# A change to a kernel

A Trainium2 kernel in raw Bass. Each change is traced through the code before it is run; then its result is given, and at the end why.

## The inputs

From the reference program:

~~~python
kernel_name = 'mk_flamingo_gated_d2_seqx_r4_1cf4bb'
~~~

The reference program's inputs, by name, type and shape:

~~~text
x: float32 [16, 256, 512]
ctx_1024: float32 [16, 256, 256]
mask_BxS2_bf1: bool [16, 256]
g_xattn: float32 [2]
g_ffn: float32 [2]
L0_xattn_Wq: float32 [512, 2048]
L0_xattn_Wk: float32 [256, 1024]
L0_xattn_Wv: float32 [256, 1024]
L0_xattn_Wo: float32 [2048, 512]
L0_ffn_router_logits: float32 [512, 8]
L0_ffn_gating_einsum: float32 [8, 2, 512, 512]
L0_ffn_linear: float32 [8, 512, 512]
L0_ffn_per_expert_scale: float32 [8]
L0_ffn_router_scale: float32 [512]
L1_xattn_Wq: float32 [512, 512]
L1_xattn_bq: float32 [512]
L1_xattn_Wk: float32 [256, 512]
L1_xattn_bk: float32 [512]
L1_xattn_Wv: float32 [256, 512]
L1_xattn_bv: float32 [512]
L1_xattn_Wkv_dca: float32 [256, 1024]
L1_xattn_bkv_dca: float32 [1024]
L1_xattn_qn_w: float32 [32]
L1_xattn_qn_b: float32 [32]
L1_xattn_kn_w: float32 [32]
L1_xattn_kn_b: float32 [32]
L1_xattn_kn_dca_w: float32 [32]
L1_xattn_kn_dca_b: float32 [32]
L1_xattn_Wo: float32 [512, 512]
L1_xattn_bo: float32 [512]
L1_ffn_proj1: float32 [2048, 512]
L1_ffn_proj1_bias: float32 [2048]
L1_ffn_proj2: float32 [512, 2048]
L1_ffn_proj2_bias: float32 [512]
L1_ffn_gate_w: float32 [512, 8]
~~~

## The kernel

This version passes the check below. Parts that the changes do not touch are left out, as marked.

~~~python
from contextlib import ExitStack
from dataclasses import dataclass
import numpy as np
import concourse.bass as bass
from concourse import mybir
F32, F32R, U8, U32, I32 = mybir.dt.float32, mybir.dt.float32r, mybir.dt.uint8, mybir.dt.uint32, mybir.dt.int32
ALU = mybir.AluOpType
ACT = mybir.ActivationFunctionType
AX = mybir.AxisListType
P = 128
B, S, D, DC = 16, 256, 512, 256
TOK = B * S
# ... lines 13 to 16 left out
NHEAD1, DCA = 16, 16
# ... lines 18 to 44 left out
def inverse_root(eng, ops, chain, at, var, eps, tmp, y, half=None):
# ... lines 46 to 52 left out
def gated_cross_attention_and_route(nc, x_in, x_half, x_out, xt_rows, ctx_rows, x_sorted, y_sorted, tile_table, weights, slots, listed, ctx_t, mask, gate, wq, wk, wv, wo,
                                    logits_w, router_scale, expert_scale, gate_ffn, identity, earlier, iotas, tag):
    HEADS = NHEAD0 // 2
    GROUPS = HEADS // 2
    TURNS = 2 * B
    PAIR = 2 * HEADS
    QW, KW = HEADS * DH0, GROUPS * DH0
    SCALE = 1.0 / float(np.sqrt(DH0))
    FC, CC = D // P, DC // P
    QT = S // P
    STAT_LINKS, TOP_LINKS, SHARE_LINKS, RUN_LINKS, PLACE_LINKS = 6, 4, 7, 2, 3
    used = []
    with ExitStack() as ctx:
        def sb(name, shape, dt=F32):
            return ctx.enter_context(nc.sbuf_tensor(tag + name, shape, dt))
        def bank(name):
            return ctx.enter_context(nc.psum_tensor(tag + name, [P, 512], F32))
# ... lines 70 to 93 left out
        k_hi, k_lo = sb("k_hi", [P, 2, GROUPS, S], F32R), sb("k_lo", [P, 2, GROUPS, S], F32R)
# ... lines 95 to 98 left out
        rsum = sb("rsum", [P, 2, 2])
# ... lines 100 to 102 left out
        ot_hi, ot_lo = sb("ot_hi", [P, 2, S], F32R), sb("ot_lo", [P, 2, S], F32R)
        taken = [0]
        def late(shape, dt=F32):
            size = int(np.prod(shape))
            flat = xn[:].rearrange("p t d -> p (t d)")[:, taken[0]:taken[0] + size]
            taken[0] += size
# ... lines 109 to 111 left out
        before, ones = late([P]), late([P])
# ... lines 113 to 128 left out
        sc = [bank("sc0"), bank("sc1")]
        ptb, avb = bank("ptb"), bank("avb")
# ... lines 131 to 139 left out
        s_ready, s_max, e_done, r_half, r_done, p_done = (
            sem("s_ready"), sem("s_max"), sem("e_done"), sem("r_half"), sem("r_done"), sem("p_done"))
        t_ready, pt_hid, pt_lod = sem("t_ready"), sem("pt_hid"), sem("pt_lod")
        av_ready, ot_hid, ot_lod = sem("av_ready"), sem("ot_hid"), sem("ot_lod")
# ... lines 144 to 152 left out
        def pieces_of(half):
            k0, q0, h0 = half * KW, half * QW, half * HEADS
            found = [(wk[:, :, k0:k0 + KW], wk_hi[:], wk_lo[:]), (wv[:, :, k0:k0 + KW], wv_hi[:], wv_lo[:])]
            for h in range(0, HEADS, 2):
                cols = slice(h * DH0, (h + 2) * DH0)
                found.append((wq[:, :, q0 + h * DH0:q0 + (h + 2) * DH0], wq_hi[:, :, cols], wq_lo[:, :, cols]))
# ... lines 159 to 164 left out
        ROOMS = ["r0", "r1", "r2", "xo0", "xo1", "xr0", "xr1", "r0", "r1", "r2"] + [f"r{n % 3}" for n in range(SET)]
# ... lines 166 to 169 left out
        def raw(n):
            a = pieces[n][0].shape[1]
            room, at = ROOMS[n][:-1], int(ROOMS[n][-1])
            rows = w_raw[:, at] if room == "r" else (xo_sb if room == "xo" else xr_sb)[:, at].rearrange("p t d -> p (t d)")
# ... lines 174 to 183 left out
        def at(f, of):
            reg, lo, hi = f
            v = of(lo)
            step = of(hi) - of(hi - 1) if hi > lo else 0
            assert all(of(k) == v + step * (k - lo) for k in range(lo, hi + 1))
            return reg * step + (v - step * lo) if step else v
        def same(f, of):
            found = {of(k) for k in range(f[1], f[2] + 1)}
# ... lines 192 to 205 left out
        def due(f, u, what):
            bb, r = divmod(u - WHEN[what], HEADS)
            return [bb] if r == 0 and same(f, lambda k: live(2 * k + bb, what)) else []
# ... lines 209 to 215 left out
        for step_no in range(FIRST, LAST):
            if 0 <= step_no + 1 < TURNS * HEADS:
                number[divmod(step_no + 1, HEADS)] = len(number)
                split_number[divmod(step_no + 1, HEADS)] = len(split_number)
            for use in SHARED + ROUTED:
                n, r = divmod(step_no - WHEN[use], HEADS)
# ... lines 222 to 230 left out
        def room(f, bb, use):
            return pj[same(f, lambda k: number[2 * k + bb, use] % 2)]
# ... lines 233 to 265 left out
        def item_psum(f, bb, use):
            b = room(f, bb, use)[:]
# ... lines 268 to 270 left out
        lg_out, rk_out = (avb[:, S + n * QT * E:S + (n + 1) * QT * E].rearrange("p (t e) -> p t e", e=E) for n in range(2))
        block = ctx.enter_context(nc.Block())
        @block.sync
        def _(sp):
# ... lines 275 to 281 left out
            def load_residual(f, bb):
                of = (x_in, x_half)[same(f, lambda k: (2 * k + bb) // B)]
                sp.dma_start(xr_sb[:, bb % 2], of[rows(f, bb), :].rearrange("(t p) d -> p t d", p=P)).then_inc(xr_loaded[bb % 2], 16)
# ... lines 285 to 353 left out
        def _(pe):
# ... lines 355 to 395 left out
            def query(f, u):
                bb, h = divmod(u, HEADS)
# ... lines 398 to 409 left out
            def scores(f, u):
                bb, h = divmod(u, HEADS)
                pe.wait_ge(pj_lod, split_made(f, bb, h))
                pe.wait_ge(s_max, count(f, u, 1))
                out = sc[u % 2][:].rearrange("p (t s) -> p t s", t=2)
                for t in range(2):
                    mm = three(out[:, t], q_hi[:, h % 2, t * P:(t + 1) * P], q_lo[:, h % 2, t * P:(t + 1) * P],
                               k_hi[:, bb % 2, h // 2], k_lo[:, bb % 2, h // 2], True, True)
                mm.then_inc(s_ready, 1)
            def turn_p(f, u):
# ... lines 420 to 425 left out
                mm.then_inc(t_ready, 1)
            def values(f, u):
                bb, h = divmod(u, HEADS)
# ... lines 429 to 432 left out
                for k in range(2):
                    mm = three(avb[:, 0:S], v_hi[:, bb % 2, k, g:g + DH0], v_lo[:, bb % 2, k, g:g + DH0],
                               pt_hi[:, u % 2, k], pt_lo[:, u % 2, k], k == 0, k == 1)
                mm.then_inc(av_ready, 1)
            def project(f, u):
                bb, h = divmod(u, HEADS)
# ... lines 439 to 443 left out
                for t in range(2):
                    mm = three(ob[t][:], ot_hi[:, u % 2, t * P:(t + 1) * P], ot_lo[:, u % 2, t * P:(t + 1) * P],
# ... lines 446 to 471 left out
            def step(f, u):
                if head(f, u + 1):
                    query(f, u + 1)
                if head(f, u):
                    scores(f, u)
# ... lines 477 to 502 left out
        def _(act):
# ... lines 504 to 507 left out
            def split(n):
# ... lines 509 to 519 left out
                nc.scalar.copy(pieces[n][1], raw(n)).then_inc(w_hid, 1)
            def high(f, bb, use):
# ... lines 522 to 524 left out
                nc.scalar.copy(item(bb, use)[0], item_psum(f, bb, use)).then_inc(pj_hid, 1)
            def step(f, u):
                if head(f, u - 3):
                    act.wait_ge(t_ready, count(f, u, -2))
                    nc.scalar.copy(pt_hi[:, (u - 3) % 2], ptb[:].rearrange("p (k s) -> p k s", k=2)).then_inc(pt_hid, 1)
                if head(f, u + 1):
                    high(f, (u + 1) // HEADS, (u + 1) % HEADS)
                if head(f, u):
                    act.wait_ge(s_max, count(f, u, 3))
                    for t in range(2):
                        e = nc.scalar.activation(prob[:, u % 4, t], prob[:, u % 4, t], ACT.Exp, bias=low_bias[:, u % 2, t:t + 1],
                                                 scale=-1.0, accum_out=rsum[:, u % 2, t:t + 1])
                    e.then_inc(e_done, 1)
                if head(f, u - 4):
                    act.wait_ge(av_ready, count(f, u, -3))
                    nc.scalar.copy(ot_hi[:, (u - 4) % 2], avb[:, 0:S]).then_inc(ot_hid, 1)
# ... lines 541 to 543 left out
                for j in range(2):
                    for bb in due(f, u, f"r{j}"):
                        act.wait_ge(pj_ready, made(f, bb, f"r{j}"))
                        nc.scalar.copy(xt1[:, 2 * j:2 * j + 2], item_psum(f, bb, f"r{j}")).then_inc(rt_done, 1)
                for bb in due(f, u, "hot"):
                    act.wait_ge(gap_done, turn(f, bb, 1 - B))
                    nc.scalar.activation(odds, gap, ACT.Exp).then_inc(odds_done, 1)
                for bb in due(f, u, "ctx"):
# ... lines 552 to 555 left out
                    nc.scalar.copy(ctx_hi, ctx_raw[:]).then_inc(c_hid, 1)
                for n in splits(f, u):
                    split(n)
                for to, first, steps in ((x_sorted, 1, FILL), (y_sorted, B // 2 + 1, FILL_LATER)):
                    if f[1] == first and f[2] > first and u in steps:
                        if u == min(steps):
                            act.wait_ge(blank_set, 1)
                        rows = bass.ds(at(f, lambda k: (len(steps) * (k - first) + steps.index(u)) * FILL_ROWS), FILL_ROWS)
# ... lines 564 to 612 left out
        def _(dve):
            def low(out, raw_in, hi):
                return nc.vector.tensor_tensor(out, raw_in, hi.bitcast(F32), ALU.subtract)
            for n, (what, more) in enumerate([(o_free, 2), (s_max, 2), (pt_lod, 1), (ot_lod, 1)]):
                nc.vector.memset(credit[:, n:n + 1], 0.0).then_inc(what, more)
            for bb in range(2):
                nc.vector.memset(rsum[:, bb], 1.0).then_inc(x_stored[bb], 16)
# ... lines 620 to 689 left out
            def share_of(f, bb):
# ... lines 691 to 699 left out
                cols = bass.ds(at(f, lambda k: (2 * k + bb - B) * 2 * QT), 2 * QT)
                then(V.tensor_scalar(weights[:, cols], share.rearrange("p t k -> p (t k)"), gate_t[:, 1:2], None, ALU.mult))
# ... lines 702 to 706 left out
            def place(f, bb):
# ... lines 708 to 715 left out
                cols = bass.ds(at(f, lambda k: (2 * k + bb - B) * 2 * QT), 2 * QT)
                V.tensor_copy(slots[:, cols], pos_f.rearrange("p t k -> p (t k)")).then_inc(place_link, 1)
# ... lines 718 to 723 left out
            def step(f, u):
# ... lines 725 to 729 left out
                if head(f, u):
# ... lines 731 to 733 left out
                    dve.wait_ge(s_ready, count(f, u, 1))
                    dve.nop(nofuse=True)
                    out = sc[u % 2][:].rearrange("p (t s) -> p t s", t=2)
# ... lines 737 to 740 left out
                if head(f, u - 1):
                    v = u - 1
                    dve.wait_ge(e_done, count(f, v, 1))
                    nc.vector.tensor_scalar(rsafe[:, v % 2], rsum[:, v % 2], TINY, None, ALU.max).then_inc(r_half, 1)
                    dve.wait_ge(r_half, count(f, v, 1))
                    nc.vector.reciprocal(rinv[:, v % 2], rsafe[:, v % 2]).then_inc(r_done, 1)
                if head(f, u - 4):
                    dve.wait_ge(ot_hid, count(f, u, -3))
# ... lines 749 to 752 left out
                if head(f, u - 4):
                    low(ot_lo[:, (u - 4) % 2], avb[:, 0:S], ot_hi[:, (u - 4) % 2]).then_inc(ot_lod, 1)
# ... lines 755 to 853 left out
def experts(nc, x_sorted, listed, tile_table, w_gate, w_out, y_sorted, identity, ident, raw_in, raw_out, in_hi, in_lo, dca_hi, dca_lo, after, tag):
    FC, HC, TT = D // P, H0 // P, TILE // P
# ... lines 856 to 858 left out
    with ExitStack() as ctx:
        def sb(name, shape, dt=F32):
            return ctx.enter_context(nc.sbuf_tensor(tag + name, shape, dt))
        def bank(name):
            return ctx.enter_context(nc.psum_tensor(tag + name, [P, 512], F32))
# ... lines 864 to 882 left out
        t_ready, xt_hid, xt_lod = sem("t_ready"), sem("xt_hid"), sem("xt_lod")
# ... lines 884 to 893 left out
        def _(sp):
# ... lines 895 to 905 left out
            def fetch(n, b):
# ... lines 907 to 912 left out
                if not (isinstance(n, int) and n == 1):
                    sp.wait_ge(t_ready, 2 * n - 2)
# ... lines 915 to 920 left out
            first = bass.ds(0, 1)
            load_in(0, first)
            sp.dma_start(table[:], tile_table.rearrange("t c -> (t c)").unsqueeze(0)).then_inc(tab_loaded, 16)
            sp.dma_start(ident[:], identity).then_inc(id_loaded, 16)
            load_out(0, first)
# ... lines 926 to 935 left out
            for n, (name, source) in enumerate((("wkv", after.wkv), ("wd", after.wd))):
# ... lines 937 to 939 left out
            for n, (name, source) in enumerate((("wq", after.wq), ("wo", after.wo))):
# ... lines 941 to 976 left out
        def _(pe):
# ... lines 978 to 981 left out
            def turn(n, b, count):
                pe.wait_ge(x_loaded[b], 16 * count)
                for j in range(2):
# ... lines 985 to 989 left out
                    mm.then_inc(t_ready, 1)
# ... lines 991 to 1032 left out
        def _(act):
            def in_high(n, b, q, count):
                act.wait_ge(in_loaded[b], 16 * count)
                nc.scalar.copy(in_hi[:, b, q], raw_in[:, b, q]).then_inc(in_hid, 1)
            def out_high(n, b, q, count):
                act.wait_ge(out_loaded[b], 16 * count)
                nc.scalar.copy(wo_hi[:, b, q], raw_out[:, b, q]).then_inc(out_hid, 1)
            def turned(n, b):
                for j in range(2):
                    act.wait_ge(t_ready, 2 * n + j + 1)
                    nc.scalar.copy(xt_hi[:, b, 2 * j:2 * j + 2], tb[j][:].rearrange("p (c s) -> p c s", c=2)).then_inc(xt_hid, 1)
            def after_high(name, made):
                act.wait_ge(after_centered, made)
                nc.scalar.copy(after.hi(in_hi)[name], raw[name]).then_inc(after_hid, 1)
# ... lines 1047 to 1062 left out
            def rows_of_y(n, b, count):
                act.wait_ge(y_ready, n + 3)
                act.wait_ge(y_stored[b], 16 * count)
                for t in range(TT):
                    y = nc.scalar.copy(y_sb[:, b, t], ob[t][:])
# ... lines 1068 to 1083 left out
            nc.scalar.copy(dca_hi[:], raw["dca"]).then_inc(dca_hid, 1)
# ... lines 1085 to 1088 left out
        def _(dve):
# ... lines 1090 to 1110 left out
            def head_means(name, n):
                of = raw[name][:, :, 0:D].rearrange("p a (h c) -> p a h c", h=NHEAD1)
                m = col_mean[:, 0:of.shape[1]]
# ... lines 1114 to 1116 left out
                V.tensor_reduce(m, of, AX.X, ALU.add).then_inc(after_meaned, 1)
                dve.wait_ge(after_meaned, 2 * n + 1)
                V.tensor_scalar(m, m, -float(NHEAD1) / D, None, ALU.mult).then_inc(after_meaned, 1)
            def center(name, n):
                of = raw[name][:, :, 0:D].rearrange("p a (h c) -> p a h c", h=NHEAD1)
                m = col_mean[:, 0:of.shape[1]]
                dve.wait_ge(after_meaned, 2 * n + 2)
                V.tensor_tensor(of, of, m.unsqueeze(3).to_broadcast([P, of.shape[1], NHEAD1, D // NHEAD1]), ALU.add).then_inc(after_centered, 1)
# ... lines 1125 to 1137 left out
            def center_bias(rows, n):
                m = col_mean[:, 0:rows.shape[1]]
                of = rows.rearrange("p a (h c) -> p a h c", h=NHEAD1)
                V.tensor_reduce(m, of, AX.X, ALU.add).then_inc(after_meaned, 1)
# ... lines 1142 to 1144 left out
                V.tensor_tensor(of, of, m.unsqueeze(3).to_broadcast([P, rows.shape[1], NHEAD1, D // NHEAD1]), ALU.add).then_inc(bias_done, 1)
# ... lines 1146 to 1161 left out
            for n, name in enumerate(("wkv", "wd")):
# ... lines 1163 to 1174 left out
            for n, rows in enumerate((raw["bd"][:, 0:1], raw["bkv"][:, :, 0], raw["bq"].unsqueeze(1))):
                center_bias(rows, 3 + n)
    clear(nc, used)
class Ahead:
    def __init__(self, b1, gate, first, b1_sb, gate_t, raw_in, in_hi, in_lo):
        self.b1, self.gate, self.first, self.b1_sb, self.gate_t = b1, gate, first, b1_sb, gate_t
# ... lines 1181 to 1185 left out
def gated_normed_attention(nc, x_in, y_sorted, weights, slots, x_out, ctx_rows, dca_hi, dca_lo, kv_dca, gate, ln_cols, ident, raw_in, raw_out, in_hi, in_lo, after, ahead, tag):
    FC, CC, HD = D // P, DC // P, D // NHEAD1
    SCALE = HD ** -0.5
    HG = P // HD
    GROUPS = NHEAD1 // HG
    PAIRS = 2 * GROUPS
    LOOP = 2 * PAIRS
# ... lines 1193 to 1195 left out
    with ExitStack() as ctx:
        def sb(name, shape, dt=F32):
            return ctx.enter_context(nc.sbuf_tensor(tag + name, shape, dt))
        def bank(name):
            return ctx.enter_context(nc.psum_tensor(tag + name, [P, 512], F32))
# ... lines 1201 to 1206 left out
        ln_sb = sb("ln_sb", [P, 6])
# ... lines 1208 to 1220 left out
        qk = sb("qk", [P, 2, 2 * S])
        prob = raw_in[:, 0].rearrange("p u (h t s) -> p u h t s", h=2, t=2)
        nmax = sb("nmax", [P, 2, 2, 4])
        rsum, rinv = sb("rsum", [P, 4, 2, 4]), sb("rinv", [P, 4, 2, 4])
        pt = sb("pt", [P, 2, HG, 2, S])
        ot_hi, ot_lo = sb("ot_hi", [P, 2, GROUPS, S], F32R), sb("ot_lo", [P, 2, GROUPS, S], F32R)
# ... lines 1227 to 1230 left out
        sc = ctx.enter_context(nc.psum_tensor(tag + "sc", [P, 2, 2, 512], F32))
        pj = [bank("pj0"), bank("pj1")]
        ptb, avb = bank("ptb"), bank("avb")
# ... lines 1234 to 1239 left out
        kinds = ("q0", "q1", "v0", "v1", "o0", "o1", "k0", "k1", "x0", "x1", "qk")
        ready, taken = {k: sem(k + "_ready") for k in kinds}, {k: sem(k + "_taken") for k in kinds}
# ... lines 1242 to 1244 left out
        s_ready, s_max, s_bias, d_done, d_summed, e_done, r_done, p_done = (
            sem("s_ready"), sem("s_max"), sem("s_bias"), sem("d_done"), sem("d_summed"), sem("e_done"), sem("r_done"), sem("p_done"))
        t_ready, pt_done, av_ready, ot_hid, ot_lod = sem("t_ready"), sem("pt_done"), sem("av_ready"), sem("ot_hid"), sem("ot_lod")
# ... lines 1248 to 1250 left out
        consts = [(ln_sb[:], ln_cols), (gate_t[:], gate), (ahead.gate_t, ahead.gate), (ahead.b1_sb, ahead.b1)]
# ... lines 1252 to 1276 left out
        for g in range(GROUPS):
            plan(2 * g - 3, "scale", g)
            plan(2 * g - 2, "qk", g)
# ... lines 1280 to 1285 left out
        def due(i, u, what):
            found = [(u - x[0], x[1:]) for x in WHEN[what] if (u - x[0]) % PAIRS == 0]
            return [(n // PAIRS,) + x for n, x in found if live(i, n // PAIRS)]
        def pair(i, u):
            return not isinstance(i, int) or 0 <= LOOP * i + u < B * PAIRS
# ... lines 1291 to 1293 left out
        def room(use):
            return pj[ORDER.index(use) % 2]
# ... lines 1296 to 1303 left out
        def all_steps(eng, step):
            for u in range(FIRST, AHEAD):
                step(0, u)
            for i in range(B // 2 - 2):
                for u in range(AHEAD, AHEAD + LOOP):
                    step(i, u)
            for u in range(AHEAD, LAST + 1 - LOOP * (B // 2 - 2)):
                step(B // 2 - 2, u)
        def root_step(ops, n, chain, at, var, scale, eps, w, t, y):
            if n == 0:
                op = ops.tensor_scalar(w, var, 0.5 * scale, 0.5 * eps, ALU.mult, ALU.add)
# ... lines 1315 to 1325 left out
        def _(sp):
            def load_x(b):
                sp.dma_start(x2[:, b % 2], x_in[b * S:(b + 1) * S, :].rearrange("(t p) d -> p t d", p=P)).then_inc(x_loaded[b % 2], 16)
            def load_ctx(b):
                sp.dma_start(ctx2[:, b % 2, :, :, DCA:].bitcast(F32), ctx_rows[b, :, :, :, DCA:]).then_inc(ctx_loaded[b % 2], 16)
            def load_dca(b):
                sp.dma_start(bkv_sb[0:DCA, 0], kv_dca[b * DCA:(b + 1) * DCA, :].rearrange("p (n d) -> p n d", n=2)).then_inc(dca_loaded, 16)
# ... lines 1333 to 1343 left out
            sp.wait_ge(taken["v0"], 1)
            load_dca(1)
            keep_dca(1)
            for b in range(2, B):
                sp.wait_ge(taken["v0"], b - 1)
# ... lines 1349 to 1351 left out
                sp.wait_ge(taken["v0"], b)
                if b == P // DCA:
# ... lines 1354 to 1356 left out
            sp.dma_start(ff_raw[0], ahead.first[0]).then_inc(ff_loaded[0], 16)
            sp.wait_ge(ready["qk"], GROUPS * (B - 1))
# ... lines 1359 to 1362 left out
            sp.dma_start(ff_raw[1], ahead.first[1]).then_inc(ff_loaded[1], 16)
        @block.tensor
        def _(pe):
# ... lines 1366 to 1369 left out
            def wait_room(i, bb, use):
# ... lines 1371 to 1374 left out
                if name[0:2] == "qk":
                    pe.wait_ge(taken["qk"], GROUPS * (2 * i + was) + int(name[2]) + 1)
                else:
                    pe.wait_ge(taken[name], 2 * i + was + 1)
            def last_out(i, bb, use, groups):
                out, t = last_room[use][:], int(use[1]) * P
                pe.wait_ge(ot_lod, GROUPS * (B - 1) + groups[-1] + 2)
                if groups[0] == 0:
                    pe.wait_ge(taken["o1"], B - 1)
                    pe.wait_ge(taken["qk"], GROUPS * B)
                for g in groups:
                    mm = three(out, ot_hi[:, bb % 2, g, t:t + P], ot_lo[:, bb % 2, g, t:t + P], wo_hi[:, g], wo_lo[:, g], g == 0, g == GROUPS - 1)
                if groups[-1] == GROUPS - 1:
                    mm.then_inc(ready[use], 1)
            def unit(i, bb, use, half):
                b = 2 * i + bb
                if use[0] == "o" and b == B - 1:
                    return
                out, t = room(use)[:], int(use[1]) * P
                if half == 0:
                    wait_room(i, bb, use)
                if use[0] == "q":
                    if half == 0:
                        pe.wait_ge(taken["x1"], b + 1)
                    for c in range(half * FC // 2, (half + 1) * FC // 2):
                        mm = three(out, xt_hi[:, c, t:t + P], xt_lo[:, c, t:t + P], wq_hi[:, c], wq_lo[:, c], c == 0, c == FC - 1)
                    last = half == 1
                elif use[0] == "o":
                    if half == 0:
                        pe.wait_ge(ot_lod, GROUPS * (b + 1) + 1)
                    for g in range(half * GROUPS // 2, (half + 1) * GROUPS // 2):
                        mm = three(out, ot_hi[:, bb % 2, g, t:t + P], ot_lo[:, bb % 2, g, t:t + P], wo_hi[:, g], wo_lo[:, g], g == 0, g == GROUPS - 1)
                    last = half == 1
                else:
                    w = slice(0, D) if use[0] == "k" else slice(D, 2 * D)
                    if use == "k0":
                        pe.wait_ge(ctx_loaded[bb % 2], 16 * (b // 2) + 16)
                        if b == 0:
                            pe.wait_ge(zeroed, 1)
                    for c in range(CC):
                        mm = three(out, ctx2[:, bb % 2, 0, c, t:t + P], ctx2[:, bb % 2, 1, c, t:t + P], wkv_hi[:, c, w], wkv_lo[:, c, w], c == 0, c == CC - 1)
                    last = True
                if last:
                    mm.then_inc(ready[use], 1)
            def turn_x(i, bb):
                pe.wait_ge(sum_done, 4 * (2 * i + bb) + 4)
                for j, use in enumerate(("x0", "x1")):
                    wait_room(i, bb, use)
                    out = room(use)[:].rearrange("p (c s) -> p c s", c=2)
                    for c in range(2):
                        for t in range(2):
                            mm = nc.tensor.transpose(out[:, c, t * P:(t + 1) * P], x2[:, bb % 2, t, (2 * j + c) * P:(2 * j + c + 1) * P], ident[:])
                    mm.then_inc(ready[use], 1)
            def turn_qk(i, bb, g):
                pe.wait_ge(scaled, GROUPS * (2 * i + bb) + g + 1)
                wait_room(i, bb, f"qk{g}")
                out = room(f"qk{g}")
# ... lines 1432 to 1448 stand in the diff
                pe.wait_ge(pt_done, head + 1)
                out = ptb[:].rearrange("p (k s) -> p k s", k=2)
                for k in range(2):
                    for t in range(2):
                        mm = nc.tensor.transpose(out[:, k, t * P:(t + 1) * P], prob[:, n % 4, j, t, k * P:(k + 1) * P], ident[:])
                mm.then_inc(t_ready, 1)
            def values(i, g):
                group = 2 * GROUPS * i + g
                bb, at = divmod(g, GROUPS)
                pe.wait_ge(pt_done, HG * group + HG + 1)
                pe.wait_ge(ot_lod, group + 1)
                if at == 0:
                    pe.wait_ge(taken["v0"], 2 * i + bb + 1)
                    pe.wait_ge(taken["v1"], 2 * i + bb + 1)
                for k in range(2):
                    for j in range(HG):
                        h = at * HG + j
                        mm = nc.tensor.matmul(avb[j * HD:(j + 1) * HD, 0:S], v[:, bb % 2, k, h * HD:(h + 1) * HD], pt[:, g % 2, j, k], start=k == 0, stop=k == 1)
                mm.then_inc(av_ready, 1)
            def project_dca(m):
                for n in range(2):
                    for c in range(CC):
                        mm = three(sc[:, m, n], dca_hi[:, c, m * P:(m + 1) * P], dca_lo[:, c, m * P:(m + 1) * P],
                                   wd_hi[:, c, n * D:(n + 1) * D], wd_lo[:, c, n * D:(n + 1) * D], c == 0, c == CC - 1)
                    mm.then_inc(dca_ready, 1)
            def turn_ahead(m):
                pe.wait_ge(ff_xn, 1)
                pe.wait_ge(e_done, B * PAIRS + m + 1)
                for j in range(2):
                    c = 2 * m + j
                    for t in range(4):
                        mm = nc.tensor.transpose(sc[:, m, j, t * P:(t + 1) * P], ahead.xn[:, t, c * P:(c + 1) * P], ident[:])
                    mm.then_inc(ff_turned, 1)
            project_dca(0)
# ... lines 1483 to 1490 stand in the diff
                    if past == 3:
                        for use in ("o0", "o1"):
                            last_out(i, u // PAIRS - 1, use, [GROUPS - 1])
                if past == 0:
                    turn_ahead(0)
                if pair(i, u - 2):
                    turn_p(i, u - 2, 0)
                if past == 0:
                    last_out(i, (u - 2) // PAIRS, "o0", [0, 1])
                if past == 1:
                    turn_ahead(1)
                if past == 2:
                    last_out(i, u // PAIRS - 1, "o0", [2])
                for bb, use, half in due(i, u, "early"):
# ... lines 1505 to 1510 stand in the diff
                    last_out(i, (u - 2) // PAIRS, "o1", [0, 1])
                if past == 2:
                    last_out(i, u // PAIRS - 1, "o1", [2])
                for bb, use, half in due(i, u, "late"):
                    unit(i, bb, use, half)
                for bb, in due(i, u, "turn"):
                    turn_x(i, bb)
                if u == -5:
                    project_dca(1)
            all_steps(pe, step)
        @block.scalar
        def _(act):
            act.wait_ge(c_loaded, 16 * len(consts))
            nc.scalar.activation(gate_t[:], gate_t[:], ACT.Tanh).then_inc(gate_done, 1)
            nc.scalar.activation(ahead.gate_t, ahead.gate_t, ACT.Tanh)
            def split_ahead(n, half):
                rows = slice(2 * half, 2 * half + 2)
                act.wait_ge(ff_loaded[n], 16)
                act.wait_ge(ready["v0"], B)
                nc.scalar.copy(ahead.first_hi[n][:, rows], ff_raw[n][:, rows]).then_inc(ff_hid, 1)
# ... lines 1531 to 1546 stand in the diff
                    for m in range(2):
                        act.wait_ge(dca_kept[m], 16)
                nc.scalar.copy(pt[:, n // 2 % 2, 2 * (n % 2) + j], ptb[:].rearrange("p (k s) -> p k s", k=2)).then_inc(pt_done, 1)
            def step(i, u):
                if u == -4:
                    act.wait_ge(ln_scaled, 1)
                for bb, half in due(i, u, "square"):
                    b = 2 * i + bb
# ... lines 1555 to 1576 stand in the diff
                        nc.scalar.copy(xt_hi[:, 2 * j:2 * j + 2], room(use)[:].rearrange("p (c s) -> p c s", c=2)).then_inc(xt_hid, 1)
                past = LOOP * i + u - (B * PAIRS - 1)
                if past in (-9, -8):
                    split_ahead(0, past + 9)
                if past in (-5, -4):
                    split_ahead(1, past + 5)
                if past in (0, 1):
                    for c in range(2 * past, 2 * past + 2):
                        turned_ahead(c)
                for bb, t in due(i, u, "store"):
                    b = 2 * i + bb
                    act.wait_ge(taken[f"o{t}"], b + 1)
                    act.dma_start(x_out[bass.ds(b * S + t * P, P), :], x_sb[:, bb % 2, t]).then_inc(x_stored[bb % 2], 16)
            all_steps(act, step)
            for bb in range(2):
                act.wait_ge(x_stored[bb], 16 * B + 32)
        @block.gpsimd
        def _(pool):
            T = nc.gpsimd.tensor_tensor
            nc.gpsimd.memset(power[:], -0.5).then_inc(power_set, 1)
            def gather(i, bb, n):
                b = 2 * i + bb
                if n == 0 and b:
                    pool.wait_ge(y_used, b)
                    pool.nop(nofuse=True)
                pool.indirect_dma_start(out=y_sb[:, n // 2, n % 2], out_offset=None, in_=y_sorted,
                                        in_offset=bass.IndirectOffsetOnAxis(ap=slots[:, 4 * b + n:4 * b + n + 1], axis=0)).then_inc(y_loaded[n], 16)
            for n in range(4):
                gather(0, 0, n)
            def step(i, u):
                for bb, n in due(i, u, "gather"):
                    gather(i, bb, n)
                if u == -2:
                    pool.wait_ge(bias_done, 1)
                if pair(i, u - 1):
                    n = u - 1
                    pool.wait_ge(r_done, LOOP * i + n + 1)
                    p, r = prob[:, n % 4], rinv[:, n % 4]
                    T(p[:, :, :, 0:DCA], p[:, :, :, 0:DCA], r[:, 0].rearrange("p (h t) -> p h t", h=2).unsqueeze(3).to_broadcast([P, 2, 2, DCA]), ALU.mult)
                    for j in range(2):
                        T(p[:, j, :, DCA:], p[:, j, :, DCA:], r[:, 1, 2 * j:2 * j + 2].unsqueeze(2).to_broadcast([P, 2, S - DCA]), ALU.mult).then_inc(p_done, 1)
                for bb, in due(i, u, "root"):
                    b = 2 * i + bb
                    pool.wait_ge(stat_done, 2 * b + 2)
                    if b == 0:
                        pool.wait_ge(power_set, 1)
                    nc.gpsimd.tensor_scalar(var[:], mv[:, :, 1], LN_EPS, None, ALU.add).then_inc(var_done, 1)
                    pool.wait_ge(var_done, b + 1)
                    T(rstd[:], var[:], power[:, 0:2], ALU.pow).then_inc(root_done, 1)
                for bb, g in due(i, u, "scale"):
                    pool.wait_ge(head_done, ROOT * (2 * i + bb + 1))
                    x = nrm[:, bb % 2, :, g * P:(g + 1) * P].rearrange("p r (h c) -> p r h c", h=HG)
                    r = hrstd[:, bb % 2].rearrange("p (r h) -> p r h", r=4)[:, :, g * HG:(g + 1) * HG].unsqueeze(3).to_broadcast([P, 4, HG, HD])
                    T(x, x, r, ALU.mult).then_inc(scaled, 1)
                if LOOP * i + u - (B * PAIRS - 1) == -4:
# ... lines 1632 to 1645 left out
        def _(dve):
# ... lines 1647 to 1649 left out
            V.memset(ctx2[:, :, :, :, 0:DCA].bitcast(F32), 0.0).then_inc(zeroed, 1)
            V.memset(credit[:, 0:1], 0.0).then_inc(x_stored[0], 32)
            V.memset(credit[:, 1:2], 0.0).then_inc(x_stored[1], 32)
            V.memset(credit[:, 2:3], 0.0).then_inc(e_done, 2)
# ... lines 1654 to 1656 left out
            def prepare_keys():
                for n in range(2):
                    dve.wait_ge(dca_ready, n + 1)
                    l = V.tensor_tensor(bkv_sb[0:DCA, 0, n], sc[0:DCA, 0, n], bd_sb[0:DCA, n], ALU.add)
                l.then_inc(dca_first, 1)
            def prepare_queries():
                dve.wait_ge(c_loaded, 16 * len(consts))
                V.tensor_scalar(ln_sb[:, 0:2], ln_sb[:, 0:2], SCALE, None, ALU.mult).then_inc(ln_scaled, 1)
                dve.wait_ge(gate_done, 1)
                V.tensor_scalar(bo_sb, bo_sb, gate_t[:, 0:1], None, ALU.mult).then_inc(bias_done, 1)
            def take_dca(m):
                for n in range(2):
                    dve.wait_ge(dca_ready, 2 * m + n + 1)
                    V.tensor_tensor(dca_sb[:, m, n], sc[:, m, n], bd_sb[:, n], ALU.add).then_inc(dca_taken, 1)
# ... lines 1671 to 1693 left out
            def links(i, u, at):
                for n, part in [(n, x) for x in range(3) for n in due(i, u - x, "head")]:
# ... lines 1696 to 1704 left out
                    root_step(V, k, head_done, 0, hsum[:], 1.0 / HD, HEAD_EPS, hroot[0][:], hroot[1][:], hrstd[:, bb % 2])
            def take(i, bb, use):
                b, t = 2 * i + bb, int(use[1])
                dve.wait_ge(ready[use], b + 1)
                if use[0] == "q":
                    if t == 0:
                        dve.wait_ge(root_done, b + 1)
                    op = V.scalar_tensor_tensor(nrm[:, bb % 2, t], room(use)[:], rstd[:, t:t + 1], bq_sb, ALU.mult, ALU.add)
                elif use[0] == "k":
# ... lines 1714 to 1718 left out
                    op = V.tensor_tensor(nrm[:, bb % 2, 2 + t], room(use)[:], bkv_sb[:, t, 0], ALU.add)
                elif use[0] == "v":
                    op = V.tensor_tensor(v[:, bb % 2, t], room(use)[:], bkv_sb[:, t, 1], ALU.add)
                else:
                    dve.wait_ge(res_done, 2 * b + t + 1)
                    op = V.scalar_tensor_tensor(x_sb[:, bb % 2, t], (last_room[use] if b == B - 1 else room(use))[:], gate_t[:, 0:1], x_sb[:, bb % 2, t], ALU.mult, ALU.add)
                op.then_inc(taken[use], 1)
            def low_ahead(n, half):
                rows = slice(2 * half, 2 * half + 2)
                dve.wait_ge(ff_hid, 2 * n + half + 1)
                low(ahead.first_lo[n][:, rows], ff_raw[n][:, rows], ahead.first_hi[n][:, rows]).then_inc(ff_lod, 1)
            def normalize_ahead(part):
# ... lines 1731 to 1743 left out
                    V.tensor_scalar(ff_var[:], ff_mv[:, :, 1], LN_EPS, None, ALU.add).then_inc(ff_stat, 1)
                else:
                    dve.wait_ge(ff_root, 1)
                    dve.wait_ge(ready["qk"], GROUPS * B)
                    for t in range(4):
                        l = V.tensor_scalar(ahead.xn[:, t], x[:, t], ff_mv[:, t, 0:1], ff_rstd[:, t:t + 1], ALU.subtract, ALU.mult)
                    l.then_inc(ff_xn, 1)
            def turned_low_ahead(c):
                dve.wait_ge(ff_xt_hid, c + 1)
                low(ahead.xt_lo[:, c], sc[:, c // 2, c % 2], ahead.xt_hi[:, c]).then_inc(ff_lod, 1)
            def step(i, u):
                if u == FIRST:
                    prepare_keys()
                    take(0, 0, "k0")
                for bb, use in due(i, u, "take"):
                    if not (use == "q0" or use == "k0" and 2 * i + bb == 0):
                        take(i, bb, use)
                links(i, u, 0)
                for bb, use in due(i, u, "take"):
                    if use == "q0":
                        take(i, bb, use)
                if pair(i, u - 1):
                    n = u - 1
                    dve.wait_ge(d_done, LOOP * i + n + 1)
                    V.tensor_reduce(rsum[:, n % 4, 0], prob[:, n % 4, :, :, 0:DCA].rearrange("p h t s -> p (h t) s"), AX.X, ALU.add).then_inc(d_summed, 1)
                for bb, in due(i, u - 1, "turn"):
                    b = 2 * i + bb
                    for j, use in enumerate(("x0", "x1")):
                        dve.wait_ge(xt_hid, 2 * b + j + 1)
                        low(xt_lo[:, 2 * j:2 * j + 2], room(use)[:].rearrange("p (c s) -> p c s", c=2), xt_hi[:, 2 * j:2 * j + 2]).then_inc(taken[use], 1)
                for bb, half in due(i, u, "hsum"):
                    b = 2 * i + bb
                    dve.wait_ge(sq_done, 2 * b + 2 - half)
                    V.tensor_reduce(hsum[:, half * 2 * NHEAD1:(half + 1) * 2 * NHEAD1], sq[:].rearrange("p r (h c) -> p (r h) c", h=NHEAD1),
                                    AX.X, ALU.add).then_inc(hsum_done, 1)
                for bb, in due(i, u, "stats"):
                    statistics(i, bb)
                links(i, u, 1)
                if pair(i, u - 1):
                    dve.wait_ge(e_done, LOOP * i + n + 3)
                    dve.wait_ge(d_summed, LOOP * i + n + 1)
                    V.reciprocal(rinv[:, n % 4], rsum[:, n % 4]).then_inc(r_done, 1)
                for bb, in due(i, u, "stats"):
                    aggregate(i, bb)
                links(i, u, 2)
                if pair(i, u + 1):
                    n = u + 1
                    N = LOOP * i + n
                    dve.wait_ge(s_ready, N + 1)
                    s = sc[:, n % 2].rearrange("p h (t s) -> p (h t) s", t=2)
# ... lines 1794 to 1799 stand in the diff
                for bb, k, t in due(i, u, "sum"):
                    add_expert(i, bb, k, t)
                if u == -8:
                    prepare_queries()
                links(i, u, 4)
                if u % 2 == 0 and pair(i, u - 4):
                    g = (u - 4) // 2
                    dve.wait_ge(ot_hid, 2 * GROUPS * i + g + 1)
                    low(ot_lo[:, g // GROUPS % 2, g % GROUPS], avb[:, 0:S], ot_hi[:, g // GROUPS % 2, g % GROUPS]).then_inc(ot_lod, 1)
                for bb, use in due(i, u, "take_late"):
                    take(i, bb, use)
                if u in (-7, -3):
                    take_dca((u + 7) // 4)
                links(i, u, 5)
                past = LOOP * i + u - (B * PAIRS - 1)
                if past in (-8, -7):
                    low_ahead(0, past + 8)
                if past in (-6, -5):
                    normalize_ahead(past + 6)
                if past in (-4, -3):
                    low_ahead(1, past + 4)
                if past == -2:
                    normalize_ahead(2)
                if past in (1, 2):
                    for c in range(2 * past - 2, 2 * past):
                        turned_low_ahead(c)
            all_steps(dve, step)
    clear(nc, used)
def feed_forward(nc, x_in, x_out, w1, w2, b2, ident, raw_in, in_hi, in_lo, dca_hi, dca_lo, ahead, tag):
    CH = 512
    FC, TC, HC = D // P, CH // P, H1 // P
    CHUNKS = TOK // CH
    used = []
    with ExitStack() as ctx:
        def sb(name, shape, dt=F32):
            return ctx.enter_context(nc.sbuf_tensor(tag + name, shape, dt))
        def bank(name):
            return ctx.enter_context(nc.psum_tensor(tag + name, [P, 512], F32))
        def sem(name):
            used.append(nc.alloc_semaphore(tag + name))
            return used[-1]
        STEPS = 4
        PIECES = 2 * HC // STEPS
        own_hi, own_lo = sb("own_hi", [P, PIECES - 3, STEPS, D], F32R), sb("own_lo", [P, PIECES - 3, STEPS, D], F32R)
        w_hi, w_lo = ([*first, ahead.third(w)] + [own[:, n] for n in range(PIECES - 3)]
                      for first, w, own in ((ahead.first_hi, in_hi, own_hi), (ahead.first_lo, in_lo, own_lo)))
        b1_sb, b2_sb, gate_t = ahead.b1_sb, sb("b2_sb", [P, D]), ahead.gate_t
        x_sb = [ahead.x_first, raw_in[:, 0, :, 0:D]]
        xn, raw_sb = ahead.xn, raw_in[:, 0, :, D:2 * D]
# ... lines 1849 to 1861 left out
        xn_done, t_ready, xt_hid, xt_lod = sem("xn_done"), sem("t_ready"), sem("xt_hid"), sem("xt_lod")
# ... lines 1863 to 1904 left out
        def _(pe):
# ... lines 1906 to 1909 left out
            def turn(n, c):
# ... lines 1911 to 1914 left out
                mm.then_inc(t_ready, 1)
            def hidden(n, b, j):
# ... lines 1917 to 1919 left out
                of, cols = 2 * (j // STEPS), slice(j % STEPS * P, (j % STEPS + 1) * P)
                for c in range(FC):
                    mm = three(hb[j % 2][:], w_hi[of][:, c, cols], w_lo[of][:, c, cols], xt_hi[b][:, c], xt_lo[b][:, c], c == 0, c == FC - 1)
                mm.then_inc(h_ready, 1)
            def out(n, j):
                pe.wait_ge(h_lod, HC * n + j + 3)
                of, at = 2 * (j // STEPS) + 1, j % STEPS
                for t in range(TC):
                    if j == 0:
                        pe.wait_ge(o_done, TC * n + t + 1)
                    mm = three(ob[t][:], h_hi[j % 2][:, t * P:(t + 1) * P], h_lo[j % 2][:, t * P:(t + 1) * P], w_hi[of][:, at], w_lo[of][:, at], j == 0, j == HC - 1)
# ... lines 1931 to 1949 left out
        def _(act):
            def split(n):
                act.wait_ge(w_loaded[n % 4], 16 * ((n - 2) // 4 + 1))
                nc.scalar.copy(w_hi[n], raw(n)).then_inc(w_hid, 1)
            def turned(n, b, c):
                act.wait_ge(t_ready, FC * (n - 1) + c + 1)
                nc.scalar.copy(xt_hi[b][:, c], tb[c % 2][:]).then_inc(xt_hid, 1)
            def chunk(i, b, last, is_first=False):
                n = 2 * i + b
                for j in range(HC):
                    act.wait_ge(h_ready, HC * n + j + 1)
                    act.wait_ge(h_lod, HC * n + j + 1)
                    nc.scalar.activation(h_f[:, j % 2], hb[j % 2][:], ACT.Gelu, bias=b1_sb[:, j:j + 1]).then_inc(gelu_done, 1)
                    act.wait_ge(gelu_done, HC * n + j + 3)
                    nc.scalar.copy(h_hi[j % 2], h_f[:, j % 2]).then_inc(h_hid, 1)
# ... lines 1965 to 2066 left out
def program(nc, a, out):
# ... lines 2068 to 2073 left out
    kv_dca = dram("kv_dca", [B * DCA, 2 * D])
# ... lines 2075 to 2077 left out
    with ExitStack() as ctx:
# ... lines 2079 to 2084 left out
        after = After(by_row(a["wq1"]), by_row(a["wkv1"]), by_row(a["wkv_dca"]), by_row(a["wo1"]), a["bq1"], a["bkv1"], a["bkv_dca"], a["bo1"], a["dca_t"])
        ident = ctx.enter_context(nc.sbuf_tensor("ident", [P, P], F32))
        raw_in = ctx.enter_context(nc.sbuf_tensor("raw_in", [P, 2, D // P, 2 * H0], F32))
        in_hi, in_lo = (ctx.enter_context(nc.sbuf_tensor(name, [P, 2, D // P, 2 * H0], F32R)) for name in ("in_hi", "in_lo"))
        dca_hi, dca_lo = (ctx.enter_context(nc.sbuf_tensor(name, [P, DC // P, B * DCA], F32R)) for name in ("dca_hi", "dca_lo"))
# ... lines 2090 to 2097 left out
def kernel(**inputs):
# ... lines 2099 to 2108 left out
    keys = np.r_[S - DCA:S, 0:S - DCA]
# ... lines 2110 to 2114 left out
    arrays = {
        "x": i["x"].reshape(TOK, D), "ctx_t": i["ctx_1024"][:, keys].swapaxes(1, 2),
        "dca_t": i["ctx_1024"][:, keys[0:DCA]].reshape(B * DCA, DC // P, P).transpose(2, 1, 0),
# ... lines 2118 to 2136 left out
~~~

## The check

Each version is built for the chip and then run in the instruction-level simulator with its race detector on. The run must end, and the outputs must be finite and agree with the reference within bounds. A version can fail by a data race, a semaphore race, a deadlock, NaN or inf, wrong values, a read of memory that it has not written, or a refusal by the build. The simulator fills memory that was never written with NaN and refuses most reads of bytes that still belong to an earlier tile. The race detector takes semaphore waits and drains, with what follows from them, as order. Queue order serves between TensorE's matmuls and transposes, except in the row-tile case below; on another engine it does not order a compute instruction's write after an earlier compute instruction's read, whatever the distance. It also counts as data races, when nothing orders them, two engines on one PSUM bank and 32-partition quadrant, reads included; two matmuls from different row tiles of one tiling mode into one bank and quadrant; and two Pool instructions in which different Q7 cores both read or both write the same 16 partitions, the cores being counted from each operand's start partition. A wait on an engine's compute instruction covers its earlier compute instructions. Most reads of SBUF or PSUM bytes last written under another tensor's name are refused, padding included.

## Change 1, to the kernel above

~~~diff
--- before.py
+++ after.py
@@ -1432,17 +1432,15 @@
                 for r in range(4):
                     mm = nc.tensor.transpose(out[:, r * P:(r + 1) * P], nrm[:, bb % 2, r, g * P:(g + 1) * P], ident[:])
                 mm.then_inc(ready["qk"], 1)
-            def scores(i, n):
-                g, first = divmod(n, 2)
-                if first == 0:
-                    pe.wait_ge(taken["qk"], 2 * GROUPS * i + g + 1)
-                pe.wait_ge(e_done, LOOP * i + n + 1)
+            def scores(i, g):
+                pe.wait_ge(taken["qk"], 2 * GROUPS * i + g + 1)
+                pe.wait_ge(e_done, LOOP * i + 2 * g + 2)
                 for t in range(2):
-                    for j in range(2):
-                        at = (2 * first + j) * HD
-                        mm = nc.tensor.matmul(sc[:, n % 2, j, t * S:(t + 1) * S], qk[at:at + HD, g % 2, t * P:(t + 1) * P],
+                    for h in range(HG):
+                        at = h * HD
+                        mm = nc.tensor.matmul(sc[:, h // 2, h % 2, t * S:(t + 1) * S], qk[at:at + HD, g % 2, t * P:(t + 1) * P],
                                               qk[at:at + HD, g % 2, S:], start=True, stop=True)
-                mm.then_inc(s_ready, 1)
+                mm.then_inc(s_ready, 2)
             def turn_p(i, n, j):
                 head = 2 * (LOOP * i + n) + j
                 pe.wait_ge(p_done, head + 1)
@@ -1483,8 +1481,6 @@
             def step(i, u):
                 if u == -1:
                     pe.wait_ge(dca_taken, 4)
-                if pair(i, u + 1):
-                    scores(i, u + 1)
                 past = LOOP * i + u - (B * PAIRS - 1)
                 if u % 2 == 0 and pair(i, u - 4):
                     values(i, (u - 4) // 2)
@@ -1505,6 +1501,8 @@
                     unit(i, bb, use, half)
                 for bb, g in due(i, u, "qk"):
                     turn_qk(i, bb, g)
+                if u % 2 and pair(i, u + 1):
+                    scores(i, (u + 1) // 2)
                 if pair(i, u - 2):
                     turn_p(i, u - 2, 1)
                 if past == 0:
@@ -1531,16 +1529,15 @@
             def turned_ahead(c):
                 act.wait_ge(ff_turned, c + 1)
                 nc.scalar.copy(ahead.xt_hi[:, c], sc[:, c // 2, c % 2]).then_inc(ff_xt_hid, 1)
-            def exps(i, n, j):
+            def exps(i, n):
                 p, s = prob[:, n % 4], sc[:, n % 2]
-                if j == 0:
-                    act.wait_ge(s_bias, LOOP * i + n + 1)
-                    nc.scalar.activation(p[:, :, :, 0:DCA], p[:, :, :, 0:DCA], ACT.Exp).then_inc(d_done, 1)
-                for t in range(2):
-                    e = nc.scalar.activation(p[:, j, t, DCA:], s[:, j, t * S + DCA:(t + 1) * S], ACT.Exp, bias=nmax[:, n % 2, 1, 2 * j + t:2 * j + t + 1],
-                                             accum_out=rsum[:, n % 4, 1, 2 * j + t:2 * j + t + 1])
-                if j == 1:
-                    e.then_inc(e_done, 1)
+                act.wait_ge(s_bias, LOOP * i + n + 1)
+                nc.scalar.activation(p[:, :, :, 0:DCA], p[:, :, :, 0:DCA], ACT.Exp).then_inc(d_done, 1)
+                for j in range(2):
+                    for t in range(2):
+                        e = nc.scalar.activation(p[:, j, t, DCA:], s[:, j, t * S + DCA:(t + 1) * S], ACT.Exp, bias=nmax[:, n % 2, 1, 2 * j + t:2 * j + t + 1],
+                                                 accum_out=rsum[:, n % 4, 1, 2 * j + t:2 * j + t + 1])
+                e.then_inc(e_done, 1)
             def copy_pt(i, n, j):
                 act.wait_ge(t_ready, 2 * (LOOP * i + n) + j + 1)
                 if LOOP * i + n == 0 and j == 0:
@@ -1555,22 +1552,24 @@
                     act.wait_ge(taken["k1" if half else "q1"], b + 1)
                     act.wait_ge(hsum_done, 2 * b + 2 - half)
                     nc.scalar.activation(sq[:], nrm[:, bb % 2, 2 * half:2 * half + 2], ACT.Square).then_inc(sq_done, 1)
-                for j in range(2):
-                    if pair(i, u):
-                        exps(i, u, j)
-                    if j == 1:
-                        for bb, g in due(i, u, "qk"):
-                            act.wait_ge(ready["qk"], GROUPS * (2 * i + bb) + g + 1)
-                            of = room(f"qk{g}")
-                            for n, cols in enumerate((slice(0, S), slice(S, S + DCA), slice(S + DCA, 2 * S))):
-                                l = nc.scalar.activation(qk[:, g % 2, cols], of[:, cols], ACT.Identity, bias=ln_sb[:, 2 * n + 1:2 * n + 2], scale=ln_sb[:, 2 * n:2 * n + 1])
-                            l.then_inc(taken["qk"], 1)
-                    if pair(i, u - 2):
-                        copy_pt(i, u - 2, j)
-                    if j == 0 and u % 2 == 0 and pair(i, u - 4):
-                        g = (u - 4) // 2
-                        act.wait_ge(av_ready, 2 * GROUPS * i + g + 1)
-                        nc.scalar.copy(ot_hi[:, g // GROUPS % 2, g % GROUPS], avb[:, 0:S]).then_inc(ot_hid, 1)
+                if u % 2 and pair(i, u):
+                    exps(i, u)
+                if pair(i, u - 2):
+                    copy_pt(i, u - 2, 0)
+                if u % 2 == 0 and pair(i, u - 4):
+                    g = (u - 4) // 2
+                    act.wait_ge(av_ready, 2 * GROUPS * i + g + 1)
+                    nc.scalar.copy(ot_hi[:, g // GROUPS % 2, g % GROUPS], avb[:, 0:S]).then_inc(ot_hid, 1)
+                if u % 2 == 0 and pair(i, u):
+                    exps(i, u)
+                for bb, g in due(i, u, "qk"):
+                    act.wait_ge(ready["qk"], GROUPS * (2 * i + bb) + g + 1)
+                    of = room(f"qk{g}")
+                    for n, cols in enumerate((slice(0, S), slice(S, S + DCA), slice(S + DCA, 2 * S))):
+                        l = nc.scalar.activation(qk[:, g % 2, cols], of[:, cols], ACT.Identity, bias=ln_sb[:, 2 * n + 1:2 * n + 2], scale=ln_sb[:, 2 * n:2 * n + 1])
+                    l.then_inc(taken["qk"], 1)
+                if pair(i, u - 2):
+                    copy_pt(i, u - 2, 1)
                 for bb, in due(i, u, "turn"):
                     for j, use in enumerate(("x0", "x1")):
                         act.wait_ge(ready[use], 2 * i + bb + 1)
@@ -1794,6 +1793,8 @@
                     V.tensor_reduce(nmax[:, n % 2, 0], s[:, :, 0:DCA], AX.X, ALU.max, negate=True).then_inc(s_max, 1)
                     V.tensor_reduce(nmax[:, n % 2, 1], s[:, :, DCA:], AX.X, ALU.max, negate=True)
                     dve.wait_ge(s_max, N + 1)
+                    if N > 3 and n % 2:
+                        dve.wait_ge(t_ready, 2 * (N - 3))
                     V.tensor_tensor(prob[:, n % 4, :, :, 0:DCA].rearrange("p h t s -> p (h t) s"), s[:, :, 0:DCA],
                                     nmax[:, n % 2, 0].unsqueeze(2).to_broadcast([P, 4, DCA]), ALU.add).then_inc(s_bias, 1)
                 links(i, u, 3)
~~~

### Trace

1. Hunks in order.
 - PE `scores(i, g)`: one call per group of HG=4 heads. It writes all four banks of `sc`, waits once on `taken["qk"]` and once on `e_done`, and raises `s_ready` by 2.
 - PE `step`: `scores` leaves the top of every step and goes after `turn_qk`, in odd steps only, before `turn_p(.., 1)`.
 - ACT `exps(i, n)`: both halves in one call.
 - ACT `step`: odd steps run `exps`, copy 0, copy 1. Even steps run copy 0, the `ot_hi` copy, `exps`, the qk copies, copy 1.
 - DVE: a new wait `t_ready >= 2*(N-3)` for odd N > 3, before the write into `prob[:, n % 4]`.
 Constants: HD=32, HG=4, GROUPS=4, PAIRS=8, LOOP=16, 128 pairs in all.

2. Are banks and row tiles still legal? Head h reads partitions 32h..32h+31 and writes `sc[:, h // 2, h % 2, ...]`. Heads 0 to 3 use banks (0,0), (0,1), (1,0), (1,1). The old form gave row `(2*first+j)*HD` to bank `(n % 2, j)` with first = n%2, the same map. Each bank sees one row tile, for t=0 and t=1 and in every group. Both operands start on the same partition, at most 96. No cross-row-tile conflict.

3. Does one `e_done` wait cover both pairs' banks? The credit is 2 and `exps` of pair N brings the count to N+3. `scores(g)` waits for 2g+2, so pair 2g-1 is done, and pair 2g-2 before it on ACT. g=0: wait 2, met by the credit. g=1: wait 4, pair 1 done. g=63: wait 128, pair 125 done. DVE's reads of those banks precede `s_bias`, which ACT waited on before its exps. Reads by either engine are therefore ordered before the new writes.

4. Start-up: `project_dca(1)` writes `sc[:, 1]` at u=-5, and `scores(0)` runs at u=-1 (-1 % 2 is 1). `pe.wait_ge(dca_taken, 4)` stands at the top of that step, so the DVE reads of both halves are finished.

5. Values of `s_ready`: after group g it is 2g+2. DVE waits N+1: for N=2g that is 2g+1, crossed by the single jump from 2g to 2g+2; for N=2g+1 exactly 2g+2. One engine raises it. The increment is on the last matmul, and the Trainium skill's tensor-engine page states that MATMULs complete in program order, so all eight products are covered. Increments above 1 from a compute instruction already occur on `e_done`.

6. `qk[:, g % 2]`: ACT writes group g at step 2g-2 after `ready["qk"]`, raised by `turn_qk(g)` in PE step 2g-2. `scores(g-2)` sits in PE step 2g-5, earlier in the same queue. The overwrite is ordered. In the other direction, `taken["qk"] >= 2*GROUPS*i+g+1` orders the reads.

7. The `prob` ring of four: pair N overwrites pair N-4, which `turn_p(N-4, 0/1)` reads in PE step N-2. Even N=2g: scores are in step N-1, so `s_ready` covers both. Odd N=2g+1: scores are in step N-2, before `turn_p(N-4, 1)`, so `s_ready` no longer covers that read. Is it left open? `turn_p(M, 1)` brings `t_ready` to 2M+2; with M=N-4 that is 2N-6 = 2*(N-3), exactly the new wait. N=5 waits for 4, pair 1 turned. N=3 is the first use of slot 3. N=127 waits for 248, pair 123 turned. ACT's write to the `DCA:` part follows `s_bias`, which DVE raises after that wait. Pool's scaling of pair N-4 precedes through `p_done`. All writers are covered. `i` comes from Python `range`, so `N > 3` is decided at build time.

8. `nmax[:, n % 2]`: DVE overwrites it for N while `exps(N-2)` used it as bias. Group g's scores waited for pair 2g-1, so both N=2g and 2g+1 are safe. For `rsum`/`rinv` slots, the reciprocal of N-2 is already earlier on DVE than `s_bias` of N.

9. Deadlock, odd PE step 2g-1: `scores(g)` needs `exps(2g-1)`, first after "square" in ACT step 2g-1. That needs `s_bias` from DVE step 2g-2, hence `s_ready` 2g from PE step 2g-3 and `t_ready` 2(2g-4), i.e. `turn_p(2g-5, 1)` in PE step 2g-3. This one needs `pt_done` of copy (2g-5, 0), in ACT step 2g-3 behind `exps(2g-3)`, whose scores came in PE step 2g-5. Every edge goes backward.

10. Even step 2g: ACT now does `copy_pt(2g-2, 0)` before `exps(2g)`. It needs `turn_p(2g-2, 0)`, which needs `p_done` from DVE's reciprocal in step 2g-1 and `e_done` of pair 2g-2, from ACT step 2g-2. `values(g-2)` needs copies of pair 2g-3, from ACT step 2g-1, and `ot_lod` from DVE step 2g-2. `av_ready` precedes the ot copy. Nothing there waits for `exps(2g)`.

11. Early units now precede `scores` in odd steps. Could one wait for a room freed only by DVE's `take_late` of that same step, behind the s_ready wait? The plan of `WHEN` is in left-out lines. A q unit's `taken["x1"]` is raised before DVE's score part. An o unit's `ot_lod` comes from an even step. `turn_qk` falls at 2g-2, which is even. The printed lines show no cycle; this residue stays unsettled.

12. Tail: the last `scores` (pairs 126, 127) is at past=-2. `turn_ahead(0)` at past=0 waits for `e_done` 129, pair 126 done; `turn_ahead(1)` waits for 130, pair 127 done. Each rewrites its own half of `sc` after its last read. `ptb` and `pt` keep their waits and relative order.

13. Weighing: the riskiest new access is DVE's write of odd pairs into `prob[:, n % 4]` against `turn_p(N-4, 1)`, closed by `dve.wait_ge(t_ready, 2 * (N - 3))`. The remaining doubt is the unseen room schedule against the later, tighter `scores` position, which would hang. The forecast is a pass.

Verdict before the run: it passes the check (chance of passing: 82 in 100).

### Result

The version passed the check. It also gave the right result on a Trainium2 chip.

## Why change 1 passed

A near version failed with a data race:

~~~text
RaceCondition: Single-core race (core 0)
WRITE(raw_in) without proper synchronization with prior op READ(raw_in) which is PE instruction #15455, but this WRITE is only synchronized with PE instructions through #15454.
Prior Instruction I-12363 :  PE Matmult wait:S[d_pt_done]>=4 out=[dt.float32@d_ptb_set:[[512, 128], [1, 128]]] in=[dt.float32@ident_set:[[128, 128], [1, 128]], dt.float32@raw_in_set+1536:[[8192, 128], [1, 128]]] start_tensor_calc=True stop_tensor_calc=True is_transpose=True tile_size=(128, 128) tile_position=(0, 0) 
[cut]
~~~

From that version to this one:

~~~diff
--- before.py
+++ after.py
@@ -1794,4 +1794,6 @@
                     V.tensor_reduce(nmax[:, n % 2, 1], s[:, :, DCA:], AX.X, ALU.max, negate=True)
                     dve.wait_ge(s_max, N + 1)
+                    if N > 3 and n % 2:
+                        dve.wait_ge(t_ready, 2 * (N - 3))
                     V.tensor_tensor(prob[:, n % 4, :, :, 0:DCA].rearrange("p h t s -> p (h t) s"), s[:, :, 0:DCA],
                                     nmax[:, n % 2, 0].unsqueeze(2).to_broadcast([P, 4, DCA]), ALU.add).then_inc(s_bias, 1)
~~~

The easiest break was the four-slot `prob` ring. DVE's biased add for pair N overwrites `prob[:, n % 4]`, which PE reads in `turn_p(N-4, 0)` and `turn_p(N-4, 1)`. Before the change, `scores(i, u + 1)` ran at the top of PE step N-1, after both reads in step N-2. `s_ready` therefore covered them.

Now the scores of odd N are issued in step N-2, before `turn_p(i, u - 2, 1)`. Even N still has its scores in step N-1. The line `dve.wait_ge(t_ready, 2 * (N - 3))` supplies the lost order: pair N-4 brings `t_ready` to 2(N-4)+2 = 2(N-3).

The near version differs only by lacking that wait. Its message names the PE read with `d_pt_done>=4`, so head 3, which is pair 1, j=1. Offset 1536 = 1024 + 512 is slot 1, second half. The message does not print the writer; likely it is DVE's add for N=5, whose scores precede `turn_p(1, 1)` in PE step 3. With the line, N=5 waits for 4.

The rule, that a write needs waits covering the earlier read on another engine, comes from the stated check and the message. The chip run of this version gave the right result; the near version on a chip is not run.

The trace in hindsight. Step 7 decided it: odd N loses the cover of `s_ready`, and 2M+2 with M=N-4 equals the new wait. Recounted, N=5 gives 4 and N=127 gives 248, which is pair 123 turned. The bounds in steps 3 and 12 also hold: 128 covers pair 125, and 129 and 130 cover pairs 126 and 127. Step 11 rested on the left-out `WHEN` plan for the early units. The pass settles that doubt, since no hang occurred in the simulator, and the chip run also ended with the right result.

To carry over. When matmuls are batched and issued earlier in a queue, list which reads later in that queue the old semaphore also covered, separately for odd and even ring slots, and check that a new wait's count reaches the last such read.
